# A change to a kernel

A Trainium2 kernel in raw Bass. Each change is traced through the code before it is run; then its result is given, and at the end why.

## The inputs

From the reference program:

~~~python
kernel_name = 'mk_perceiver_d1_seqx_r2_ca53b5'
~~~

The reference program's inputs, by name, type and shape:

~~~text
x: float32 [8, 64, 512]
ctx_1024: float32 [8, 1601, 512]
mask_BxS2_ik0: int32 [8, 1601]
L0_xattn_q_w: float32 [512, 512]
L0_xattn_q_b: float32 [512]
L0_xattn_k_w: float32 [512, 512]
L0_xattn_k_b: float32 [512]
L0_xattn_v_w: float32 [512, 512]
L0_xattn_v_b: float32 [512]
L0_attn_W_q: float32 [512, 512]
L0_ffn_gate_w: float32 [512, 8]
L0_ffn_gate_b: float32 [8]
L0_ffn_w1: float32 [8, 512, 2048]
L0_ffn_b1: float32 [8, 2048]
L0_ffn_w2: float32 [8, 2048, 512]
L0_ffn_b2: float32 [8, 512]
~~~

## The kernel

This version passes the check below. Parts that the changes do not touch are left out, as marked.

~~~python
from contextlib import ExitStack
import concourse.bass as bass
from concourse import mybir
ALU = mybir.AluOpType
ACT = mybir.ActivationFunctionType
AX = mybir.AxisListType
F32 = mybir.dt.float32
F32R = mybir.dt.float32r
BF16 = mybir.dt.bfloat16
I32 = mybir.dt.int32
U32 = mybir.dt.uint32
P = 128
BANK = 512
B, S, D = 8, 64, 512
LASTB = B - 1
T = B * S
TT = T // P
C = D // P
# ... lines 19 to 27 left out
E, F = 8, 2048
LASTE = E - 1
NP = F // 512
FC = 4
SLOTS = 192
ST = 2
TAIL = SLOTS - P
BLOCKS = -(-T // SLOTS)
CAP = BLOCKS * SLOTS
HI, LO_TAIL, LO_MAIN = slice(0, SLOTS), slice(SLOTS, SLOTS + TAIL), slice(SLOTS + TAIL, 2 * SLOTS)
SCALE = float(HD) ** -0.5
EPS = 1e-5
LOWEST = -3.0e38
def steps_of(last):
    steps = []
    for h in range(2):
        v = [("v", h, j) for j in range((KT + 1) // 2)]
        k = [] if h and last else [("k", 1 - h, j) for j in range(2 * NKC)]
        s = [[("s", 4 * h + 2 * i + rt, j) for j in (2 * u, 2 * u + 1) for rt in range(2)]
             for i in range(2) for u in range(2)]
        e = [("e", 4 * h + r, 0) for r in range(4)]
        t, w = [("t", 2 * h, 0)], [("w", 2 * h, 0), ("w", 2 * h + 1, 0)]
# ... lines 50 to 56 stand in the diff
            a = [("a", 0, j) for j in range(EARLY)]
            steps += k[:1] + a[:1] + k[1:2] + a[1:2] + k[2:3] + a[2:] + k[3:4] + [("l", 0, 0)] + k[4:5]
        else:
            steps += k[:5]
        steps += t + k[5:6] + w[:1] + k[6:] + w[1:]
    return steps
EARLY = TT - 1
EARLY_Q = 1
EARLY_B = 2 * EARLY
MINE = slice(0, EARLY * P)
STEPS = [steps_of(False), steps_of(True)]
ITEMS = [[s for s in steps if s[0] in "vskanq"] for steps in STEPS]
KV = [[s for s in items if s[0] in "kv"] for items in ITEMS]
NW = len(ITEMS[0])
NKV = len(KV[0])
FIRST_K = 2 * NKC
FIRST_C, REST_C = slice(0, C // 2), slice(C // 2, C)
# ... lines 74 to 81 stand in the diff
    return FILLED.index(name) + 1
def copied(name):
    return COPIED.index(name) + 1
def turns(step):
    if step[0] not in "tw":
# ... lines 87 to 113 left out
    last = j - PTD if j >= PTD else max(m for m in range(NPT) if m % PTD == j) - NPT
    return last + 1 + PTD
def layer(nc, x, ctxT, mask, qwT, kwT, vwT, wqT, bias3, v_b, gate_w, gate_b, w1, b1, w2, b2, out):
    with ExitStack() as top:
        def sem(name):
            return top.enter_context(nc.semaphore(name))
        def sb(stack, name, shape, dt):
            return stack.enter_context(nc.sbuf_tensor(name, shape, dt))
        x_rows = nc.dram_tensor("x_rows", (E * CAP, D), F32).ap()
        y_rows = nc.dram_tensor("y_rows", (LASTE * SLOTS, D), F32).ap()
        x_by_expert = x_rows.rearrange("(e s) d -> e s d", e=E)
        y_by_expert = y_rows.rearrange("(e s) d -> e s d", e=LASTE)
        work = [top.enter_context(nc.psum_tensor(f"work{i}", [P, BANK], F32)) for i in range(4)]
# ... lines 127 to 130 left out
        qT = sb(top, "qT", [P, C, T], F32)
# ... lines 132 to 135 left out
        xs = sb(top, "xs", [P, TT, D], F32)
        hn = sb(top, "hn", [P, TT, D], F32)
        with ExitStack() as m:
# ... lines 139 to 147 left out
            summed = sb(m, "summed", [P, 2 * P], F32)
# ... lines 149 to 154 left out
            xnT = sb(m, "xnT", [P, C, T], F32)
# ... lines 156 to 158 left out
        with ExitStack() as m:
            hT = sb(m, "hT", [P, C, T], F32)
            gT = sb(m, "gT", [P, C, T], F32)
# ... lines 162 to 175 left out
            idxf = sb(m, "idxf", [P, TT, 8], F32)
            iota_e = sb(m, "iota_e", [P, TT, E], F32)
            iota_s = sb(m, "iota_s", [P, SLOTS], F32)
            slot_id = sb(m, "slot_id", [P, BLOCKS, ST], F32)
            ones16 = sb(m, "ones16", [P, P], BF16)
            before = sb(m, "before", [P, P], BF16)
            wts = sb(m, "wts", [P, 4, TT], F32)
# ... lines 183 to 185 left out
            row_f = sb(m, "row_f", [P, 2, TT], F32)
            row_i = sb(m, "row_i", [P, 2, TT], U32)
            y_f = sb(m, "y_f", [P, 2, TT], F32)
            y_i = sb(m, "y_i", [P, 2, TT], U32)
            slot_f = sb(m, "slot_f", [P, 2, TT], F32)
            ours = sb(m, "ours", [P, 2, TT], F32)
            wk = sb(m, "wk", [P, 2, TT], F32)
# ... lines 193 to 195 left out
            total = sb(m, "total", [P, 4], F32)
# ... lines 197 to 199 left out
            cwT = sb(m, "cwT", [E, T], F32)
            placeT = sb(m, "placeT", [E, T], F32)
            place_e = sb(m, "place_e", [E, T], F32R)
# ... lines 203 to 205 left out
            xn = [sb(m, f"xn_{n}", [P, TT, D], F32R) for n in ("hi", "lo")]
            w1s = [sb(m, f"w1_{n}", [P, 2, C, 512], F32R) for n in ("hi", "lo")]
            hf = sb(m, "hf", [P, FC, SLOTS], F32)
# ... lines 209 to 211 left out
            hs = sb(m, "h", [P, 2, FC, 2 * SLOTS], F32R)
            xg = sb(m, "xg", [P, C, 2, SLOTS], F32R)
            pick = sb(m, "pick", [P, TT, SLOTS], F32R)
            put = sb(m, "put", [P, ST, T], F32R)
        wq2 = raw[:].rearrange("p a c n -> p (a c n)")[:, 0:C * D].rearrange("p (c n) -> p c n", c=C)
        vb = hn[:, TT - 1]
# ... lines 218 to 242 left out
        folded_done, att_rows = sem("low_rows_moved"), sem("attention_rows_ready")
        pt_full, pt_hi, pt_lo = sem("probabilities_transposed"), sem("probabilities_hi"), sem("probabilities_lo")
        pt_used = sem("probabilities_used")
        pv_free = sem("weighted_values_drained")
        mask_done = sem("mask_ready")
        att_over = sem("attention_over")
# ... lines 249 to 251 left out
        m_full, m_out = sem("mid_psum_full"), sem("mid_psum_copied")
        x_add, ln2 = sem("residual_added"), sem("residual_normalised")
        pre_done = sem("self_scores_ready")
        gate_diff, gate_exp = sem("gate_difference"), sem("gate_exponential")
        x_hi, x_lo = sem("moe_input_hi"), sem("moe_input_lo")
# ... lines 257 to 261 left out
        cw_done, cwT_done = sem("expert_weights_ready"), sem("expert_weights_transposed")
# ... lines 263 to 268 left out
        x_init, x_sent, ld_xr = sem("token_rows_initialised"), sem("token_rows_sent"), sem("expert_rows_loaded")
        base_done, rows_done, wk_done = sem("row_bases_ready"), sem("row_numbers_ready"), sem("row_weights_ready")
        y_main, y_low, y_sum = sem("output_rows_copied"), sem("output_low_lane_copied"), sem("output_tail_summed")
        y_stored, got = sem("output_rows_stored"), sem("output_rows_fetched")
# ... lines 273 to 279 stand in the diff
            return 0 if ph == 0 else 1 + E * (ph - 1) + e
        last_banks = [yb[2], yb[3], work[0], work[1]]
        block = top.enter_context(nc.Block())
        def own(eng, sem, value):
# ... lines 284 to 293 left out
        def _(sp):
# ... lines 295 to 323 left out
            sp.dma_start(xs[:], x.rearrange("(t p) d -> p t d", p=P)).then_inc(ld2[0], 16)
            sp.dma_start(vb, v_b.broadcast_to([P, D])).then_inc(ld2[0], 16)
            def first_rows(e):
                sp.dma_start(x_by_expert[e, 0:T], x).then_inc(x_init, 16)
                sp.dma_start(x_by_expert[e, T:CAP], x[0:CAP - T]).then_inc(x_init, 16)
# ... lines 329 to 334 left out
            first_rows(LASTE)
            sp.wait_ge(c_lo, NKC * B)
            sp.dma_start(wq2, wqT.rearrange("(c p) n -> p c n", p=P)).then_inc(ld2[1], 16)
            sp.wait_ge(w_free, count(LASTB, 1, ("v", 1, TPH - 1)))
            sp.dma_start(b1r[:], b1.rearrange("e (k j) -> (e k) j", j=P)).then_inc(ld2[4], 16)
# ... lines 340 to 356 left out
            def load_x(ph, e):
# ... lines 358 to 360 left out
                low, mid, high = ph * SLOTS, ph * SLOTS + P, (ph + 1) * SLOTS
                sp.dma_start(xrow[:, 0], src[:, low:mid, :].rearrange("o p d -> p (o d)")).then_inc(ld_xr, 16)
                sp.dma_start(xrow[0:TAIL, 1], src[:, mid:high, :].rearrange("o p d -> p (o d)")).then_inc(ld_xr, 16)
            def expert(ph, e, fresh=False, last=False):
                for p in range(NP):
                    if p < NP - 1:
                        load_w1(ph, e, p + 1, fresh and p == 0)
                    elif not last:
                        load_w1(ph, e + 1, 0)
                    load_w2(ph, e, p, fresh and p < 2)
                    if p == 1 and not last:
                        if fresh:
                            sp.wait_ge(x_sent, 16 * 2 * TT)
                        load_x(ph, e + 1)
            def experts(ph):
# ... lines 376 to 379 left out
                with nc.Fori(1, LASTE, engines=(mybir.EngineType.SP,), hint_back_edge=True) as e:
                    expert(ph, e)
                expert(ph, LASTE, last=True)
            experts(0)
            def crowded_experts(ph):
                experts(ph)
                if ph == BLOCKS - 1:
                    sp.wait_ge(y_out, TT * (scattered(ph, LASTE) + 2))
            overflow(sp, crowded_experts)
            for t in range(TT):
                sp.wait_ge(y_out, TT + t + 1)
                sp.dma_start(out[t * P:(t + 1) * P, :], xs[:, t]).then_inc(stored, 16)
            sp.wait_ge(stored, 16 * TT)
        @block.gpsimd
        def _(pool):
# ... lines 395 to 412 left out
            for t in range(TT):
                pool.tensor_tensor(xs[:, t], xs[:, t], vb, ALU.add).then_inc(vb_done, 1)
# ... lines 415 to 418 left out
            pool.sem_inc(att_over, 1)
            pool.wait_ge(att_over, 4)
# ... lines 421 to 425 left out
            pool.iota(slot_id[:], pattern=[[SLOTS, BLOCKS], [P, ST]], base=1, channel_multiplier=1,
                      allow_small_or_imprecise_dtypes=True).then_inc(zeroed, 1)
            pool.wait_ge(zeroed, 4)
            pool.tensor_scalar(slot_id[TAIL:P, :, 1], slot_id[TAIL:P, :, 1], -float(TAIL), None,
                               ALU.add).then_inc(zeroed, 1)
# ... lines 431 to 435 left out
            pool.iota(row_base[:], pattern=[[0, TT], [CAP, E]], base=-1, channel_multiplier=0,
                      allow_small_or_imprecise_dtypes=True).then_inc(base_done, 1)
            for t in range(TT):
                pool.wait_ge(x_hi, t + 1)
                pool.tensor_tensor(xn[1][:, t], hn[:, t], xn[0][:, t].bitcast(F32), ALU.subtract).then_inc(x_lo, 1)
            pool.wait_ge(rows_done, 1)
            pool.wait_ge(x_init, 16 * 2 * E)
            for k in range(2):
                for t in range(TT):
                    pool.indirect_dma_start(x_rows, bass.IndirectOffsetOnAxis(ap=row_i[:, k, t:t + 1], axis=0),
                                            hn[:, t], None).then_inc(x_sent, 16)
            for e in range(LASTE):
# ... lines 448 to 450 left out
                pool.dma_start(y_by_expert[e, P:SLOTS], y_out_rows[0:TAIL, 1]).then_inc(y_stored, 16)
            pool.wait_ge(wk_done, 1)
            pool.wait_ge(xg_full, 2)
            pool.wait_ge(y_stored, 32 * LASTE)
            for k in range(2):
                for t in range(TT):
                    pool.indirect_dma_start(got_rows[:, k, t], None, y_rows,
                                            bass.IndirectOffsetOnAxis(ap=y_i[:, k, t:t + 1], axis=0)).then_inc(got, 16)
        @block.scalar
        def _(act):
            def copy(dst, src, signal):
                act.activation(dst, src, ACT.Copy).then_inc(signal, 1)
            def ctx_hi(b, k):
                act.wait_ge(ld_raw[k % 2], 16 * (2 * b + k // 2 + 1))
                copy(cx[0][:, :, k * CC:(k + 1) * CC], raw[:, k % 2], c_hi)
            def root(o, ts):
                act.wait_ge(var_done, o)
                act.activation(stat[:, 44 + ts[0]:45 + ts[-1]], stat[:, 40 + ts[0]:41 + ts[-1]],
                               ACT.Sqrt).then_inc(root_done, 1)
            def key_hi(h, j, bank):
                k, m = j // 2, j % 2
                act.activation(kk[0][:, m, keys(k)], wide(work[bank], k), ACT.Identity,
                               bias=biasT[:, C + 2 * h + m:C + 2 * h + m + 1]).then_inc(kv_hi, 1)
            def kv_item(b, last, step):
                kind, h, j = step
                bank = bank_of(last, step)
                act.wait_ge(w_full, count(b, last, step))
                if kind == "k":
                    key_hi(h, j, bank)
                else:
                    n = min(2, KT - 2 * j)
                    src = by_pair((ptp if spare(step) else work)[bank], n)
                    dst = value_parts(vv, j, n)[0]
                    act.activation(dst[0], src[0], ACT.Copy)
                    copy(dst[1], src[1], kv_hi)
# ... lines 486 to 492 left out
            copy(biasT[:], pv[:, 0:3 * C], t_out)
            first = slice(0, D // 2)
            act.wait_ge(ld_kw0, 16)
            copy(kw[0][:, FIRST_C, first], kwraw[:, FIRST_C, first], kw0_hi)
            act.wait_ge(ld_c0, 16)
            copy(cx[0][:, FIRST_C, 0:CC], raw[:, 0, FIRST_C], c0_hi)
            act.wait_ge(ld_kw[0], 16)
            copy(kw[0][:, REST_C, first], kwraw[:, REST_C, first], w_hi)
            act.wait_ge(ld_raw[0], 16)
            copy(cx[0][:, REST_C, 0:CC], raw[:, 0, REST_C], c_hi)
# ... lines 503 to 505 left out
            root(1, range(TT))
            ctx_hi(0, 2)
            first_keys(range(2, 4))
            for c in range(C):
                act.wait_ge(t_full, c + 2)
                copy(xnT[:, c], yb[c][:], t_out)
# ... lines 512 to 515 left out
            copy(vw[0][:].rearrange("p (a b) n -> p a b n", a=2), vwraw, w_hi)
            for c in range(C):
                act.wait_ge(t_full, C + 2 + c)
                act.activation(qT[:, c], yb[c][:], ACT.Identity, bias=biasT[:, c:c + 1]).then_inc(q_done, 1)
                if c == 1:
                    act.wait_ge(ld_kw[1], 16)
                    copy(kw[0][:, :, D // 2:D], kwraw[:, :, D // 2:D], w_hi)
            first_keys(range(6, FIRST_K))
            def exponentials(b, r):
                act.wait_ge(nmx_done, 8 * b + r + 1)
                row = pr[:, r % 4, 0:LKP]
                total = rsum[:, b, r:r + 1] if isinstance(b, int) else rsum[:, bass.ds(b, 1), r]
                act.activation(row, row, ACT.Exp, bias=nmx[:, r:r + 1], accum_out=total).then_inc(exp_done, 1)
            def pt_item(b, j):
                act.wait_ge(pt_full, NPT * b + j + 1)
                act.wait_ge(pt_used, NPT * b + pt_before(j))
                n = min(2, KT - 2 * (j % TPH))
                copy(pt[:, j % PTD, 0:n, :, 0, :],
# ... lines 534 to 539 stand in the diff
            LAST_READ = {(CC * (k + 1) - 1) // (2 * P): k for k in range(NKC)}
            def body(b, last=False):
                for step in STEPS[last]:
                    kind, a, j = step
                    if kind in "kv":
                        kv_item(b, last, step)
                    if kind == "v" and a == 1 and j in LAST_READ and not last:
                        ctx_hi(b + 1, LAST_READ[j])
                    if kind == "e":
# ... lines 549 to 551 left out
                    if kind == "w":
                        fold(b, last, a)
                    if kind == "l":
                        root(2, range(EARLY))
# ... lines 556 to 559 left out
            act.sem_inc(att_over, 1)
            act.activation(stat[:, 60:61], ones[:, 0:1], ACT.Sqrt)
            def w1_part(ph, e, p, fresh=False):
                s, n = p % 2, e + E * ph
                act.wait_ge(ld_w1[s], 16 * (2 * n + p // 2 + 1))
                if not fresh:
                    act.wait_ge(h_full, FC * (NP * n + p - 1))
                copy(w1s[0][:, s], w1raw[:, s], w1_hi)
            def w2_part(ph, e, p, fresh=False):
                s, n = p % 2, e + E * ph
                act.wait_ge(ld_w2[s], 16 * (2 * n + p // 2 + 1))
                if not fresh:
                    act.wait_ge(p2_used, NP * n + p - 1)
                copy(w2s[0][:, s], w2raw[:, s], w2_hi)
            def first_weights(p):
                w1_part(0, 0, p, True)
                w2_part(0, 0, p, True)
            def turned(k, t, bank):
                act.wait_ge(m_full, filled(f"turn{k}_{t}"))
                copy(hT[:, :, t * P:(t + 1) * P], bank[:].rearrange("p (c n) -> p c n", c=C), m_out)
# ... lines 580 to 604 stand in the diff
                    copy(xg[:, 2 * i:2 * i + 2, 0], yb[2 + i][:, 0:2 * SLOTS].rearrange("p (c n) -> p c n", c=2), xg_hi)
            def outputs(ph, e):
                act.wait_ge(p2_used, NP * (e + E * ph + 1))
                o = scattered(ph, e)
                if not (isinstance(o, int) and o == 0):
                    act.wait_ge(y_put, TT * o)
                else:
                    act.wait_ge(y_stored, 32 * LASTE)
                for i in range(ST):
                    copy(ys[0][:, i], yb[i][:], y_hi)
            def output_rows(e):
# ... lines 616 to 618 left out
                copy(y_low_rows[0:TAIL], yb[1][TAIL:P, :], y_low)
                copy(y_out_rows[:, 0], yb[0][:], y_main)
            def expert(ph, e, fresh=False, first=False, last=False):
                n = e + E * ph
                def low_part(p, f):
                    c = FC * (NP * n + p) + f
                    act.wait_ge(h_full, c + 1)
                    if not (fresh and p == 0):
# ... lines 627 to 629 left out
                    act.activation(hf[:, f], work[f][:, SLOTS:2 * SLOTS], ACT.Identity, bias=bias).then_inc(h_part, 1)
                def hidden_hi(p, f):
                    act.wait_ge(h_sum, FC * (NP * n + p) + f + 1)
                    if f == 0 and not (fresh and p < 2):
                        act.wait_ge(p2_used, NP * n + p - 1)
                    act.activation(hs[:, p % 2, f, HI], hf[:, f], ACT.Relu).then_inc(h_hi, 1)
                for p in range(NP):
                    if p == NP - 1 and not last:
                        w1_part(ph, e + 1, 0)
                    if p < NP - 1 and not (fresh and p == 0):
                        w1_part(ph, e, p + 1)
                    if not (fresh and p < 2):
                        w2_part(ph, e, p)
# ... lines 643 to 654 left out
            def experts(ph):
                if ph:
                    w1_part(ph, 0, 0)
                gathered(E * ph)
                expert(ph, 0, ph == 0, first=True)
                with nc.Fori(1, LASTE, engines=(mybir.EngineType.Activation,), hint_back_edge=True) as e:
                    expert(ph, e)
                expert(ph, LASTE, last=True)
                outputs(ph, LASTE)
            act.wait_ge(gate_diff, 1)
            act.activation(wts[:, 1], wts[:, 0], ACT.Exp).then_inc(gate_exp, 1)
# ... lines 666 to 668 left out
        def _(pe):
# ... lines 670 to 676 left out
            def plain(dst, lhs, rhs, n=C):
                for c in range(n):
                    last = pe.matmul(dst, lhs(c), rhs(c), start=(c == 0), stop=(c == n - 1))
                return last
# ... lines 681 to 696 left out
            def score_pair(b, last, a, k):
# ... lines 698 to 701 left out
                for i, j in PASSES:
                    for rt in range(2):
                        rows = slice(2 * HD * rt, 2 * HD * (rt + 1))
                        ins = pe.matmul(wide(work[bank_of(last, both[rt])], k), qbd[i][rows, cc, :],
# ... lines 706 to 712 left out
            def turn_tile(t, bank):
                for c in range(C):
                    last = pe.transpose(bank[:, c * P:(c + 1) * P], hn[:, t, c * P:(c + 1) * P], ident[:])
                return last
            def early_query(m_, bank):
                return plain(bank[:, MINE], lambda c: wq2[:, c, m_ * P:(m_ + 1) * P], lambda c: hT[:, c, MINE])
            def item(b, last, step):
                kind, a, k = step
# ... lines 721 to 731 left out
                elif kind == "v":
                    value_item(a, k, bank)
                elif kind == "a":
                    pe.wait_ge(att_rows, 4 * EARLY_B)
                    turn_rows_of(k, bank).then_inc(w_full, 1)
                elif kind == "n":
                    pe.wait_ge(ln2, k + 1)
                    turn_tile(k, bank).then_inc(w_full, 1)
                elif kind == "q":
                    if k == 0:
                        pe.wait_ge(ld2[1], 16)
                        pe.wait_ge(w_free, count(b, last, ("n", 0, EARLY - 1)))
                    early_query(k, bank).then_inc(w_full, 1)
            READY = {(0, 0): ((kw0_hi, w_hi), (c0_hi, c_hi)), (0, 1): ((c0_lo, c_lo),), (1, 0): ((kw0_lo, w_lo),)}
            for m in range(2):
                for i, j in PASSES:
                    for c in range(C):
# ... lines 749 to 751 left out
                        last = pe.matmul(work[m][:, 0:KC], kw[i][:, c, m * P:(m + 1) * P], cx[j][:, c, 0:KC],
                                         start=(c == 0 and (i, j) == PASSES[0]), stop=(c == C - 1 and (i, j) == PASSES[-1]))
                last.then_inc(w_full, 1)
            for j in range(2, 4):
                key_item(0, 0, j, work[j])
# ... lines 757 to 762 left out
            for j in range(4, 6):
                pe.wait_ge(w_free, j - 3)
                key_item(0, 0, j, work[j % 4])
            pe.wait_ge(t_out, C + 1)
            pe.wait_ge(ld_qw, 16)
            for m_ in range(C):
                plain(yb[m_][:], lambda c: qwraw[:, c, m_ * P:(m_ + 1) * P],
                      lambda c: xnT[:, c]).then_inc(t_full, 1)
            for j in range(6, FIRST_K):
                pe.wait_ge(w_free, j - 3)
                key_item(0, 0, j, work[j % 4])
# ... lines 774 to 787 left out
            def weigh(b, last, j):
# ... lines 789 to 791 left out
                if first == 0 and sums is pv:
                    pe.wait_ge(pv_free, 4 * b + g + 1)
# ... lines 794 to 821 left out
            pe.sem_inc(att_over, 1)
            def self_scores(t, bank):
                plain(bank[:, 0:P], lambda c: hT[:, c, t * P:(t + 1) * P],
                      lambda c: gT[:, c, t * P:(t + 1) * P]).then_inc(m_full, 1)
            def self_values(t, bank):
                pe.wait_ge(pre_done, 2 * (t + 1))
                pe.matmul(bank[:], pre[:, t], hn[:, t], start=True, stop=True).then_inc(m_full, 1)
            def logits(t):
                pe.wait_ge(m_out, copied(f"turn1_{t}"))
                return plain(work[0][:, t * E:(t + 1) * E], lambda c: hT[:, c, t * P:(t + 1) * P], lambda c: gw[:, c])
            pe.wait_ge(w_free, count(LASTB, 1, ITEMS[1][-1]))
            early_query(1, work[0]).then_inc(m_full, 1)
            pe.wait_ge(pt_lo, NPT * B + PTD)
            pe.wait_ge(att_rows, 4 * B)
            turn_rows_of(EARLY, yb[0]).then_inc(m_full, 1)
            pe.wait_ge(ld2[4], 16)
            pe.wait_ge(pv_free, 4 * B)
# ... lines 839 to 868 stand in the diff
                for u in range(t + 1):
                    last = pe.matmul(work[1][:, t * E:(t + 1) * E], (before if u == t else ones16)[:], chosen[:, u],
                                     start=(u == 0), stop=(u == t))
            last.then_inc(m_full, 1)
# ... lines 873 to 875 left out
            last.then_inc(m_full, 1)
            def gather(n):
                pe.wait_ge(pick_done, TT * (n + 1))
                for c in range(C):
                    dst = yb[2 + c // 2][:, (c % 2) * SLOTS:(c % 2 + 1) * SLOTS]
                    for t in range(TT):
                        for i in range(2):
                            last = pe.matmul(dst, xn[i][:, t, c * P:(c + 1) * P], pick[:, t],
# ... lines 884 to 886 left out
            def turn_tokens(n):
                pe.wait_ge(ld_xr, 32 * n)
                for st, rows in ((0, P), (1, TAIL)):
                    for c in range(C):
                        dst = yb[2 + c // 2][:, (c % 2) * SLOTS + st * P:(c % 2) * SLOTS + st * P + rows]
# ... lines 892 to 894 left out
            def places(o):
# ... lines 896 to 921 left out
            def hidden(n, p, fresh=False):
# ... lines 923 to 926 left out
                for f in range(FC):
                    if not fresh:
                        pe.wait_ge(h_sum, FC * (NP * n + p) + f - 3)
                    for c in range(C):
                        pe.matmul(work[f][:, 0:2 * SLOTS], w1s[0][:, s, c, f * P:(f + 1) * P],
                                  xg[:, c].rearrange("p i n -> p (i n)"), start=c == 0, stop=False)
                        last = pe.matmul(work[f][:, 0:SLOTS], w1s[1][:, s, c, f * P:(f + 1) * P], xg[:, c, 0],
# ... lines 934 to 956 left out
            def biases():
                pe.wait_ge(cwT_done, 1)
                pe.wait_ge(ld2[5], 16)
                for t in range(TT):
                    pe.matmul(yb[t][:], cwT[:, t * P:(t + 1) * P], b2s[:], start=True, stop=True).then_inc(m_full, 1)
            def turn_rows():
                for t in range(TT):
                    last = pe.transpose(yb[2][0:E, t * P:(t + 1) * P], place[:, t, 0:E], ident[:])
                last.then_inc(m_full, 1)
# ... lines 966 to 968 left out
                last.then_inc(m_full, 1)
# ... lines 970 to 1009 left out
        def _(dve):
            steps = [0]
            def step(ins):
                ins.then_inc(chain, 1)
                steps[0] += 1
            def join():
                dve.wait_ge(chain, steps[0])
# ... lines 1017 to 1022 left out
            def layer_norm(src, dst, signal, o, ts=range(TT)):
                for t in ts:
                    step(dve.bn_aggr(mv[:, t], st[:, t]))
                join()
                v, root, y, z = (stat[:, c + ts[0]:c + 1 + ts[-1]] for c in (40, 44, 32, 48))
                dve.tensor_scalar(v, mv[:, ts[0]:ts[-1] + 1, 1], EPS, None, ALU.add).then_inc(var_done, 1)
                dve.wait_ge(root_done, o)
                for ins in (lambda: dve.reciprocal(y, root),
                            lambda: dve.tensor_tensor(z, y, y, ALU.mult),
                            lambda: dve.tensor_tensor(z, z, v, ALU.mult),
                            lambda: dve.tensor_scalar(z, z, -0.5, 1.5, ALU.mult, ALU.add),
                            lambda: dve.tensor_tensor(y, y, z, ALU.mult)):
                    step(ins())
                    join()
                for t in ts:
                    dve.tensor_scalar(dst[:, t], src[:, t], mv[:, t, 0:1], stat[:, 32 + t:33 + t],
                                      ALU.subtract, ALU.mult).then_inc(signal, 1)
            def convert_mask(b):
                dve.wait_ge(ld_mask, 16 * (b + 1))
                dve.tensor_scalar(negmask[:, 0:LK], pr[:, 0, 0:LK].bitcast(I32), 0.0, LOWEST,
                                  ALU.is_gt, ALU.mult).then_inc(mask_done, 1)
# ... lines 1044 to 1061 left out
            layer_norm(xin, xin, ln1, 1)
            def key_lo(h, j, bank):
# ... lines 1064 to 1066 left out
                dve.scalar_tensor_tensor(out=kk[1][:, m, sl], in0=wide(work[bank], k),
                                         scalar=biasT[:, col:col + 1], in1=kk[0][:, m, sl].bitcast(F32),
                                         op0=ALU.add, op1=ALU.subtract).then_inc(w_free, 1)
# ... lines 1070 to 1082 left out
            def row_weights(ts):
                bs = slice(2 * ts.start, 2 * ts.stop)
                dve.wait_ge(exp_done, 8 * bs.stop)
                for a in range(2):
                    for odd in range(2):
                        step(dve.tensor_copy(rtok[odd * S:(odd + 1) * S, ts.start:ts.stop, a:16:2],
                                             rsum[a * S:(a + 1) * S, bs.start + odd:bs.stop:2, :]))
                join()
                step(dve.reciprocal(rtok[:, ts.start:ts.stop], rtok[:, ts.start:ts.stop]))
                join()
            def scaled(t, bank):
                return dve.tensor_tensor(hn[:, t].rearrange("p (h d) -> p h d", d=HD),
                                         bank[:].rearrange("p (h d) -> p h d", d=HD),
                                         rtok[:, t].rearrange("p (h o) -> p h o", o=1).broadcast_to([P, 16, HD]), ALU.mult)
            def residual(t):
                step(dve.tensor_tensor(xs[:, t], xs[:, t], hn[:, t], ALU.add))
                join()
                statistics(xs, [t])
            def item(b, last, step):
                kind, a, k = step
                bank = (ptp if spare(step) else work)[bank_of(last, step)]
                if kind in "kv":
                    dve.wait_ge(kv_hi, NKV * b + FIRST_K + KV[last].index(step) + 1)
                if kind == "k":
                    key_lo(a, k, bank_of(last, step))
                elif kind == "v":
# ... lines 1109 to 1113 left out
                elif kind == "a":
# ... lines 1115 to 1119 left out
                elif kind == "n":
# ... lines 1121 to 1123 left out
                elif kind == "q":
                    dve.wait_ge(w_full, count(b, last, step))
                    dve.tensor_copy(gT[:, k, MINE], bank[:, MINE]).then_inc(w_free, 1)
                elif kind == "s":
                    own(dve, w_full, count(b, last, step))
                    sl = keys(k)
                    dve.tensor_tensor_reduce(pr[:, a % 4, sl], wide(bank, k), negmask[:, sl], SCALE, LOWEST,
                                             ALU.add, ALU.max, smx[:, a, k:k + 1]).then_inc(w_free, 1)
                    if k == NKC - 1:
# ... lines 1133 to 1136 left out
                        dve.tensor_scalar(nmx[:, a:a + 1], nmx[:, a:a + 1], 1024.0, 1 / 1024.0,
                                          ALU.mult, ALU.mult).then_inc(nmx_done, 1)
# ... lines 1139 to 1144 left out
            def group_out(b, last, g):
                own(dve, folded_done, 4 * b + g + 1)
                sums = sum_bank(last, g)
                for rt in range(2):
                    rows = slice(2 * HD * rt, 2 * HD * (rt + 1))
                    ins = dve.tensor_tensor(summed[rows], sums[rows, rt * 2 * P:(rt + 1) * 2 * P], folded[rows], ALU.add)
                ins.then_inc(pv_free, 1)
                dve.wait_ge(pv_free, 4 * b + g + 2)
                for a in range(HPC):
                    rows, cols = slice(HD * a, HD * (a + 1)), slice(S * (a % 2), S * (a % 2 + 1))
                    low = slice(P + S * (a % 2), P + S * (a % 2 + 1))
                    tok = slice(b * S, (b + 1) * S) if isinstance(b, int) else bass.ds(b * S, S)
                    ins = dve.tensor_tensor(qT[rows, g, tok], summed[rows, cols], summed[rows, low], ALU.add)
                ins.then_inc(att_rows, 1)
            def body(b, last=False):
                for step in STEPS[last]:
# ... lines 1161 to 1169 stand in the diff
                        dve.wait_ge(vb_done, TT)
# ... lines 1171 to 1176 stand in the diff
                        query_blocks(b, 1)
                    if step == ("s", 7, NKC - 1) and not last:
                        query_blocks(b + 1, 0)
                if not last:
# ... lines 1181 to 1193 left out
            dve.sem_inc(pv_free, 1)
# ... lines 1195 to 1199 left out
            dve.sem_inc(att_over, 1)
            dve.wait_ge(m_full, filled("att3"))
            step(scaled(EARLY, yb[0]))
            join()
            residual(EARLY)
            layer_norm(xs, hn, ln2, 3, range(EARLY, TT))
            def w1_part(n, p):
                s = p % 2
                dve.wait_ge(w1_hi, NP * n + p + 1)
                dve.tensor_tensor(w1s[1][:, s], w1raw[:, s], w1s[0][:, s].bitcast(F32),
                                  ALU.subtract).then_inc(w1_lo, 1)
            def w2_part(n, p):
                s = p % 2
                dve.wait_ge(w2_hi, NP * n + p + 1)
                dve.tensor_tensor(w2s[1][:, s], w2raw[:, s], w2s[0][:, s].bitcast(F32),
                                  ALU.subtract).then_inc(w2_lo, 1)
            def add(t, bank):
                dve.wait_ge(m_full, filled(f"own{t}"))
                step(dve.tensor_tensor(xs[:, t], xs[:, t], bank[:], ALU.add))
                join()
                statistics(xs, [t])
            def blocks(t, bank):
                dve.wait_ge(m_full, filled(f"pre{t}"))
# ... lines 1223 to 1239 stand in the diff
            step(dve.tensor_tensor(logit[:], work[0][:, 0:TT * E].rearrange("p (t e) -> p t e", t=TT), gb[:], ALU.add))
            join()
            for t in range(TT):
                step(dve.max(top8[:, t], logit[:, t]))
            join()
            for t in range(TT):
                step(dve.max_index(idx8[:, t], top8[:, t], logit[:, t]))
            dve.tensor_tensor(wts[:, 0], top8[:, :, 1], top8[:, :, 0], ALU.subtract).then_inc(gate_diff, 1)
            join()
            step(dve.tensor_copy(idxf[:], idx8[:]))
            join()
            for k in range(2):
                step(dve.tensor_tensor(best[:, k], iota_e[:], idxf[:, :, k:k + 1].broadcast_to([P, TT, E]),
                                       ALU.is_equal))
            join()
            dve.tensor_tensor(chosen[:], best[:, 0], best[:, 1], ALU.add).then_inc(chosen_done, 1)
            dve.wait_ge(m_full, filled("earlier"))
            dve.wait_ge(chosen_done, 1)
            dve.scalar_tensor_tensor(out=place[:, :, 0:E], in0=work[1][:, 0:TT * E].rearrange("p (t e) -> p t e", t=TT),
                                     scalar=1.0, in1=chosen[:], op0=ALU.add, op1=ALU.mult).then_inc(place_done, 1)
# ... lines 1260 to 1264 left out
            def gathered(n):
                for i in range(2):
                    dve.wait_ge(xg_hi, 2 * n + i + 1)
                    dve.tensor_tensor(xg[:, 2 * i:2 * i + 2, 1], yb[2 + i][:, 0:2 * SLOTS].rearrange("p (c n) -> p c n", c=2),
                                      xg[:, 2 * i:2 * i + 2, 0].bitcast(F32), ALU.subtract).then_inc(xg_lo, 1)
            def row(e):
                mine = ident[0:E, e:e + 1] if isinstance(e, int) else ident[0:E, bass.ds(e, 1)]
                dve.tensor_scalar(place_e[:], placeT[:], mine, None, ALU.mult).then_inc(row_done, 1)
# ... lines 1273 to 1277 left out
            def output_rows(e):
                dve.wait_ge(y_low, e + 1)
                dve.tensor_tensor(y_out_rows[0:TAIL, 1], yb[1][0:TAIL, :], y_low_rows[0:TAIL], ALU.add).then_inc(y_sum, 1)
            def add_rows():
                dve.wait_ge(wk_done, 1)
                dve.wait_ge(got, 16 * 2 * TT)
                for k in range(2):
                    for t in range(TT):
                        step(dve.scalar_tensor_tensor(out=xs[:, t], in0=got_rows[:, k, t], scalar=wk[:, k, t:t + 1],
                                                      in1=xs[:, t], op0=ALU.mult, op1=ALU.add))
                    join()
# ... lines 1289 to 1292 left out
            def add_outputs(o, e):
                dve.wait_ge(y_out, TT * (o + 1))
                for t in range(TT):
                    dve.wait_ge(y_put, TT * o + t + 1)
                    col = cw[:, t, e:e + 1] if isinstance(e, int) else cw[:, t, bass.ds(e, 1)]
                    src = last_banks[t] if isinstance(o, int) and o == 0 else yb[2 + t % 2]
                    dve.scalar_tensor_tensor(out=xs[:, t], in0=src[:], scalar=col, in1=xs[:, t],
                                             op0=ALU.mult, op1=ALU.add).then_inc(y_out, 1)
            def biases():
# ... lines 1302 to 1307 stand in the diff
                    dve.wait_ge(h_part, FC * (NP * n + p) + f + 1)
                    dve.tensor_tensor(hf[:, f], work[f][:, 0:SLOTS], hf[:, f], ALU.add).then_inc(h_sum, 1)
                def hidden_lo(p, f):
                    dve.wait_ge(h_hi, FC * (NP * n + p) + f + 1)
                    for lo, part in ((LO_MAIN, slice(0, P)), (LO_TAIL, slice(P, SLOTS))):
                        ins = dve.scalar_tensor_tensor(out=hs[:, p % 2, f, lo], in0=hf[:, f, part], scalar=0.0,
                                                       in1=hs[:, p % 2, f, part].bitcast(F32), op0=ALU.max,
                                                       op1=ALU.subtract)
                    ins.then_inc(h_lo, 1)
                for p in range(NP):
                    if p == NP - 1 and not last:
# ... lines 1319 to 1325 stand in the diff
                        if f == FC - 1 and p == NP - 1 and not last:
                            gathered(n + 1)
                        if f:
                            hidden_lo(p, f - 1)
                    hidden_lo(p, FC - 1)
                    if p == 0 and not first:
                        if ph:
                            outputs(scattered(ph, e) - 1)
# ... lines 1334 to 1339 stand in the diff
                    if p == 1 and (ph or last):
                        row(e)
                    if p == 2 and (ph or last):
                        puts(ph, scattered(ph, e))
                    if p == 3 and last and not ph:
                        add_rows()
            def experts(ph):
                if ph:
                    w1_part(E * ph, 0)
                    gathered(E * ph)
                expert(ph, 0, ph == 0, first=True)
                with nc.Fori(1, LASTE, engines=(mybir.EngineType.DVE,), hint_back_edge=True) as e:
                    expert(ph, e)
                expert(ph, LASTE, last=True)
                outputs(scattered(ph, LASTE))
                add_outputs(scattered(ph, LASTE), LASTE)
                dve.wait_ge(y_out, TT * (scattered(ph, LASTE) + 2))
            picks(0)
            dve.wait_ge(base_done, 1)
            step(dve.tensor_tensor(row_base[:], place[:, :, 0:E], row_base[:], ALU.add))
            join()
            for k in range(2):
                step(dve.tensor_tensor(row_sum[:, k], best[:, k], row_base[:], ALU.mult))
            join()
            step(dve.tensor_reduce(row_f[:], row_sum[:], AX.X, ALU.add))
# ... lines 1365 to 1371 stand in the diff
                step(dve.tensor_scalar(place[:, :, ph * E:(ph + 1) * E], place[:, :, 0:E], -float(ph * SLOTS), None,
                                       ALU.add))
            join()
            step(dve.reciprocal(wts[:, 2], wts[:, 0]))
            join()
            step(dve.tensor_tensor(wts[:, 3], wts[:, 1], wts[:, 2], ALU.mult))
            gathered(0)
            dve.wait_ge(m_full, filled("total"))
            step(dve.tensor_reduce(total[:, 0:1], yb[0][:, 0:E], AX.X, ALU.max))
            join()
            for k, dst in ((0, cw), (1, cw2)):
                step(dve.tensor_tensor(dst[:], best[:, k], wts[:, 2 + k].rearrange("p (t o) -> p t o", o=1)
                                       .broadcast_to([P, TT, E]), ALU.mult))
# ... lines 1385 to 1408 stand in the diff
    import numpy as np
    import concourse.bacc as bacc
    from concourse.bass_utils import run_bass_kernel_spmd
    def a(name):
# ... lines 1413 to 1415 left out
    arrays = {
        "x": a("x").reshape(T, D), "ctxT": ctxT, "mask": a("mask_BxS2_ik0"),
        "qwT": a("L0_xattn_q_w").T, "kwT": a("L0_xattn_k_w").T, "vwT": a("L0_xattn_v_w").T,
        "wqT": a("L0_attn_W_q").T,
# ... lines 1420 to 1422 left out
        "w1": a("L0_ffn_w1"), "b1": a("L0_ffn_b1"), "w2": a("L0_ffn_w2"), "b2": a("L0_ffn_b2"),
# ... lines 1424 to 1426 left out
    args = [nc.dram_tensor(n, v.shape, mybir.dt.from_np(v.dtype), kind="ExternalInput").ap()
            for n, v in arrays.items()]
    out = nc.dram_tensor("out", (T, D), F32, kind="ExternalOutput").ap()
# ... lines 1430 to 1432 left out
~~~

## The check

Each version is built for the chip and then run in the instruction-level simulator with its race detector on. The run must end, and the outputs must be finite and agree with the reference within bounds. A version can fail by a data race, a semaphore race, a deadlock, NaN or inf, wrong values, a read of memory that it has not written, or a refusal by the build. The simulator fills memory that was never written with NaN and refuses most reads of bytes that still belong to an earlier tile.

## Change 1, to the kernel above

~~~diff
--- before.py
+++ after.py
@@ -50,7 +50,7 @@
         steps += s[0] + v[0:2] + s[1] + e[0:1] + v[2:3] + e[1:2] + v[3:4] + s[2] + v[4:6] + s[3]
         if h and last:
             turned, queried = [("n", 0, j) for j in range(EARLY)], [("q", 0, m) for m in range(EARLY_Q)]
-            steps += v[6:] + e[2:] + turned + queried + t + w[:1] + w[1:]
+            steps += v[6:] + e[2:] + turned + t + queried + w
             continue
         steps += e[2:3] + v[6:] + e[3:]
         if last:
@@ -74,8 +74,8 @@
 NPT = 2 * (KT + 1)
 PTD = 3
 TPH = KT // 2 + 1
-FILLED = (["q0_1", "att3", "b1", "q0_2", "q0_3", "pre0", "pre1", "turn0_3", "pre2", "q1", "own0", "pre3", "own1", "own3",
-           "own2", "turn1_0", "turn1_1", "turn1_2", "turn1_3", "logits", "earlier", "total", "places", "weights",
+FILLED = (["q0_1", "att3", "b1", "q0_2", "q0_3", "turn0_3", "pre0", "pre1", "pre2", "own0", "own1", "own2", "q1", "pre3",
+           "own3", "turn1_0", "turn1_1", "turn1_2", "turn1_3", "logits", "earlier", "total", "places", "weights",
            "b2_0", "b2_1", "b2_2", "b2_3"])
 COPIED = [n for n in FILLED if n[:4] == "turn" or n[0] == "q" or n == "b1"]
 def filled(name):
@@ -273,7 +273,7 @@
         y_out = sem("expert_output_added")
         stored = sem("output_stored")
         yb = ptp + [pv]
-        turn_banks = [yb[2], work[2], yb[0], yb[1]]
+        turn_banks = [work[1], work[2], yb[2], work[3]]
         def sum_bank(last, g):
             return work[3] if last and g == 3 else pv
         def scattered(ph, e):
@@ -534,6 +534,8 @@
                      ptp[j % PTD][:, 0:n * 2 * P].rearrange("p (n r d) -> p n r d", n=n, r=2), pt_hi)
             def fold(b, last, g):
                 act.wait_ge(pt_used, NPT * b + TPH * (g + 1) + PTD)
+                if last and g == 3:
+                    act.wait_ge(pv_free, 4 * b + g + 1)
                 sums = sum_bank(last, g)
                 act.activation(folded[0:2 * HD, :], sums[2 * HD:P, 0:2 * P], ACT.Copy)
                 act.activation(folded[2 * HD:P, :], sums[0:2 * HD, 2 * P:4 * P], ACT.Copy).then_inc(folded_done, 1)
@@ -580,25 +582,31 @@
             def early_query(m_):
                 act.wait_ge(m_full, filled(f"q0_{m_}"))
                 copy(gT[:, m_, MINE], work[m_ - 1][:, MINE], m_out)
+            def tokens_hi(t):
+                act.wait_ge(ln2, TT + t + 1)
+                copy(xn[0][:, t], hn[:, t], x_hi)
+            act.wait_ge(att_over, 4)
+            w1_part(0, 0, 0, True)
             early_query(1)
             act.wait_ge(m_full, filled("b1"))
             copy(b1T[:], pv[:, 0:P], m_out)
             root(3, range(EARLY, TT))
             for m_ in range(2, C):
                 early_query(m_)
-            act.wait_ge(att_over, 4)
             turned(0, EARLY, yb[1])
-            w1_part(0, 0, 0, True)
+            w2_part(0, 0, 0, True)
+            first_weights(1)
+            root(4, range(EARLY))
             act.wait_ge(m_full, filled("q1"))
-            copy(gT[:, :, EARLY * P:T], yb[2][:].rearrange("p (c n) -> p c n", c=C), m_out)
-            w2_part(0, 0, 0, True)
-            root(4, range(TT))
-            for t in range(TT):
+            copy(gT[:, :, EARLY * P:T], work[3][:].rearrange("p (c n) -> p c n", c=C), m_out)
+            for t in range(EARLY):
+                tokens_hi(t)
+            for t in range(EARLY):
+                if t == EARLY - 1:
+                    root(5, range(EARLY, TT))
                 turned(1, t, turn_banks[t])
-            for t in range(TT):
-                act.wait_ge(ln2, TT + t + 1)
-                copy(xn[0][:, t], hn[:, t], x_hi)
-            first_weights(1)
+            turned(1, EARLY, turn_banks[EARLY])
+            tokens_hi(EARLY)
             def gathered(n):
                 for i in range(2):
                     act.wait_ge(xg_full, 2 * n + i + 1)
@@ -839,30 +847,31 @@
             pe.transpose(pv[:, 0:P], b1r[:], ident[:]).then_inc(m_full, 1)
             for m_ in range(2, C):
                 early_query(m_, work[m_ - 1]).then_inc(m_full, 1)
-            pe.wait_ge(m_out, copied("q0_3"))
-            self_scores(0, work[0])
-            self_scores(1, work[1])
             pe.wait_ge(ln2, TT)
             turn_tile(EARLY, yb[1]).then_inc(m_full, 1)
-            self_scores(2, work[2])
+            pe.wait_ge(m_out, copied("q0_3"))
+            for t in range(EARLY):
+                self_scores(t, work[t])
+            self_values(0, yb[0])
+            self_values(1, yb[3])
+            self_values(2, yb[2])
             pe.wait_ge(m_out, copied("turn0_3"))
             for m_ in range(C):
-                last = plain(yb[2][:, m_ * P:(m_ + 1) * P], lambda c: wq2[:, c, m_ * P:(m_ + 1) * P],
+                last = plain(work[3][:, m_ * P:(m_ + 1) * P], lambda c: wq2[:, c, m_ * P:(m_ + 1) * P],
                              lambda c: hT[:, c, EARLY * P:T])
             last.then_inc(m_full, 1)
-            self_values(0, yb[0])
             pe.wait_ge(m_out, copied("q1"))
-            self_scores(3, yb[1])
-            self_values(1, yb[3])
-            self_values(3, work[1])
-            self_values(2, work[0])
-            for t in range(TT):
+            self_scores(EARLY, yb[1])
+            self_values(EARLY, yb[1])
+            for t in range(EARLY):
                 pe.wait_ge(ln2, TT + t + 1)
                 turn_tile(t, turn_banks[t]).then_inc(m_full, 1)
             pe.wait_ge(ld2[2], 16)
-            for t in range(TT):
-                last = logits(t)
-            last.then_inc(m_full, 1)
+            for t in range(EARLY):
+                logits(t)
+            pe.wait_ge(ln2, TT + EARLY + 1)
+            turn_tile(EARLY, turn_banks[EARLY]).then_inc(m_full, 1)
+            logits(EARLY).then_inc(m_full, 1)
             pe.wait_ge(zeroed, 7)
             pe.wait_ge(chosen_done, 1)
             for t in range(TT):
@@ -1161,9 +1170,9 @@
                     kind, a, j = step
                     for i in turns(step):
                         pt_item(b, i)
-                    if kind == "w":
-                        if last and a == 2:
-                            row_weights(range(EARLY, TT))
+                    if kind == "w" and not (last and a == 2):
+                        if last and a == 3:
+                            group_out(b, last, 2)
                         group_out(b, last, a)
                     if kind == "a" and j == 0:
                         dve.wait_ge(att_rows, 4 * EARLY_B)
@@ -1171,6 +1180,8 @@
                         row_weights(range(EARLY))
                     if kind == "l":
                         layer_norm(xs, hn, ln2, 2, range(EARLY))
+                    if kind == "q":
+                        row_weights(range(EARLY, TT))
                     if kind in "vskanq":
                         item(b, last, step)
                     if step == ("s", 3, NKC - 1):
@@ -1223,17 +1234,17 @@
                 for a in range(2):
                     r = slice(S * a, S * (a + 1))
                     dve.tensor_copy(pre[r, t, r], bank[r, r]).then_inc(pre_done, 1)
+            w1_part(0, 0)
             dve.wait_ge(zeroed, 7)
             for t in range(EARLY):
                 blocks(t, work[t])
-            w1_part(0, 0)
             add(0, yb[0])
+            add(1, yb[3])
+            add(2, yb[2])
+            layer_norm(xs, hn, ln2, 4, range(EARLY))
             blocks(EARLY, yb[1])
-            add(1, yb[3])
-            add(3, work[1])
-            add(2, work[0])
-            layer_norm(xs, hn, ln2, 4)
-            w2_part(0, 0)
+            add(EARLY, yb[1])
+            layer_norm(xs, hn, ln2, 5, range(EARLY, TT))
             dve.wait_ge(ld2[3], 16)
             dve.wait_ge(m_full, filled("logits"))
             dve.tensor_copy(ones_e[:], ones[0:E, :]).then_inc(placeT_done, 1)
@@ -1302,6 +1313,25 @@
                 for t in range(TT):
                     dve.wait_ge(m_full, filled(f"b2_{t}"))
                     dve.tensor_tensor(xs[:, t], xs[:, t], yb[t][:], ALU.add).then_inc(y_out, 1)
+            def places_and_weights():
+                dve.wait_ge(m_full, filled("places"))
+                step(dve.tensor_copy(placeT[:], yb[2][0:E, :]))
+                dve.wait_ge(m_full, filled("weights"))
+                dve.tensor_copy(cwT[:], yb[3][0:E, :]).then_inc(cwT_done, 1)
+                chosen_e = idxf[:, :, 0:2].rearrange("p t k -> p k t")
+                step(dve.scalar_tensor_tensor(out=slot_f[:], in0=chosen_e, scalar=-float(CAP), in1=row_f[:],
+                                              op0=ALU.mult, op1=ALU.add))
+                step(dve.tensor_scalar(ours[:], chosen_e, float(LASTE), None, ALU.is_lt))
+                join()
+                step(dve.scalar_tensor_tensor(out=ours[:], in0=slot_f[:], scalar=float(SLOTS), in1=ours[:],
+                                              op0=ALU.is_lt, op1=ALU.mult))
+                step(dve.scalar_tensor_tensor(out=y_f[:], in0=chosen_e, scalar=float(SLOTS), in1=slot_f[:],
+                                              op0=ALU.mult, op1=ALU.add))
+                join()
+                step(dve.tensor_tensor(wk[:], wts[:, 2:4], ours[:], ALU.mult))
+                step(dve.tensor_tensor(y_f[:], y_f[:], ours[:], ALU.mult))
+                join()
+                dve.tensor_copy(y_i[:], y_f[:]).then_inc(wk_done, 1)
             def expert(ph, e, fresh=False, first=False, last=False):
                 n = e + E * ph
                 def summed_up(p, f):
@@ -1319,7 +1349,7 @@
                         w1_part(n + 1, 0)
                     if p < NP - 1 and not (fresh and p == 0):
                         w1_part(n, p + 1)
-                    if not (fresh and p < 2):
+                    if not (fresh and p == 0):
                         w2_part(n, p)
                     for f in range(FC):
                         summed_up(p, f)
@@ -1334,6 +1364,7 @@
                         else:
                             output_rows(e - 1)
                     if p == 0 and isinstance(n, int) and n == 0:
+                        places_and_weights()
                         biases()
                     if p == 1 and ph and not first:
                         add_outputs(scattered(ph, e) - 1, e - 1)
@@ -1365,7 +1396,6 @@
             join()
             dve.tensor_copy(row_i[:], row_f[:]).then_inc(rows_done, 1)
             w1_part(0, 1)
-            w2_part(0, 1)
             dve.wait_ge(gate_exp, 1)
             step(dve.tensor_scalar(wts[:, 0], wts[:, 1], 1.0, None, ALU.add))
             for ph in range(1, BLOCKS):
@@ -1385,24 +1415,7 @@
             join()
             dve.tensor_tensor(cw[:], cw[:], cw2[:], ALU.add).then_inc(cw_done, 1)
             dve.tensor_scalar(crowded[:], total[:, 0:1], float(SLOTS), None, ALU.is_gt).then_inc(flag_done, 1)
-            dve.wait_ge(m_full, filled("places"))
-            step(dve.tensor_copy(placeT[:], yb[2][0:E, :]))
-            dve.wait_ge(m_full, filled("weights"))
-            dve.tensor_copy(cwT[:], yb[3][0:E, :]).then_inc(cwT_done, 1)
-            chosen_e = idxf[:, :, 0:2].rearrange("p t k -> p k t")
-            step(dve.scalar_tensor_tensor(out=slot_f[:], in0=chosen_e, scalar=-float(CAP), in1=row_f[:],
-                                          op0=ALU.mult, op1=ALU.add))
-            step(dve.tensor_scalar(ours[:], chosen_e, float(LASTE), None, ALU.is_lt))
-            join()
-            step(dve.scalar_tensor_tensor(out=ours[:], in0=slot_f[:], scalar=float(SLOTS), in1=ours[:],
-                                          op0=ALU.is_lt, op1=ALU.mult))
-            step(dve.scalar_tensor_tensor(out=y_f[:], in0=chosen_e, scalar=float(SLOTS), in1=slot_f[:],
-                                          op0=ALU.mult, op1=ALU.add))
-            join()
-            step(dve.tensor_tensor(wk[:], wts[:, 2:4], ours[:], ALU.mult))
-            step(dve.tensor_tensor(y_f[:], y_f[:], ours[:], ALU.mult))
-            join()
-            dve.tensor_copy(y_i[:], y_f[:]).then_inc(wk_done, 1)
+            w2_part(0, 0)
             experts(0)
             overflow(dve, experts)
 def kernel(**inputs):
~~~

### Trace

1. Inventory, in diff order.
 - `steps_of`: in the last batch, `t` moves before `queried`.
 - `FILLED`: new order of the mid-section fills.
 - `turn_banks`: now work[1], work[2], yb[2], work[3].
 - ACT `fold`: new `pv_free` wait for the last g == 3.
 - ACT mid section: `att_over` wait and w1 slot 0 come first; w2 slot 0 and `first_weights(1)` come before `root(4)`; q1 is read from work[3]; new `tokens_hi` and `root(5)`.
 - PE mid section: reordered to match.
 - DVE body: `group_out(2)` moves into step w3, `row_weights` into step q.
 - DVE mid section: two layer norms (4 and 5).
 - New `places_and_weights`, called in expert 0 at p == 0. `w2_part(0, 1)` moves to p == 1, `w2_part(0, 0)` to just before `experts(0)`.

2. Do the PE increments match `FILLED`? PE issues q0_1 (work[0]), att3 (yb[0]), b1 (pv), q0_2, q0_3, turn0_3, pre0..2, own0..2, q1, pre3, own3, turn1_0..2, turn1_3, logits. `logits(0..2)` carry no increment. That is the list exactly. `COPIED` becomes q0_1, b1, q0_2, q0_3, turn0_3, q1, turn1_0..3, and ACT increments `m_out` in that order.

3. Attention tail. Without `group_out(2)` between w2 and w3 on DVE, can ACT's `fold(3)` overwrite `folded` while DVE still reads it? The new wait is `pv_free >= 4b+4`. `pv_free` starts at 1, since `group_out` waits for 4b+g+2 after its own increment, so group 2 brings it to 4b+4. The increment sits on the last add that reads `folded`. The overwrite is ordered.

4. Does that wait close a cycle? DVE at w3 runs its `pt_item`s and then `group_out(2)`, which needs `folded_done` 4b+3 from ACT's w2 step. ACT's fold(2) waits only on `pt_used`. PE for group 3 accumulates into work[3], and its printed `pv_free` wait applies only when `sums is pv`. DVE's `pt_item`s need ACT's copies. The ACT lines just before `if kind == "w"` are partly unseen, but a fold that waits `pt_used` up to TPH*4+PTD must already follow those copies. No cycle is visible.

5. `summed` is written by group 3 after group 2's reads on the same engine, and the Vector queue is strict FIFO. The Trainium skill (VectorE: DVE Perf Modes) warns about same-engine read-after-write; here the read-after-write is guarded by the `pv_free` wait inside `group_out`, and the remaining pair is write-after-read. `row_weights(range(EARLY, TT))` at q waits `exp_done` 64. All `e` steps precede q in ACT's order, so it is met. `rtok` is first needed by `scaled(EARLY, yb[0])`.

6. pv is next written by b1, after `pv_free >= 32`. That is 4·7+2+2, so group 2 has drained. work[3] is next written by q1, after `att_rows >= 32` was waited for att3, so group 3 has drained.

7. ACT start of the mid section. `w1s` reuses attention memory, so the write must follow all engines. `att_over >= 4` now stands before `w1_part(0, 0, 0, True)`. The DVE lines just before its `sem_inc(att_over, 1)` are left out; Pool's writes into this stack rest on the same count.

8. Loads. SP issues load_w1(1), load_w2(0), load_w1(2), load_w2(1), then waits for `x_sent`. ACT's `first_weights(1)` needs load_w2(1), which stands behind load_w1(2), and that reuses raw slot 0 and needs DVE's `w1_part(0, 0)`. Does DVE reach it? It follows layer_norm 3, whose `root(3)` ACT issues earlier, and it now precedes `blocks`. It needs `w1_hi` 1, ACT's first copy. Satisfied without `root(4)`. The bodies of the load functions are left out.

9. Mid-section waits. turn0_3 needs `ln2 >= 4`: layer_norm 3 with `root(3)`. ACT reaches `root(3)` after q0_1 and b1, which PE issues without waiting on `m_out`. `self_scores(0..2)` overwrite work[0..2] after `m_out` reaches q0_3. `self_values(0..2)` need `pre_done` 2, 4, 6 from `blocks`. q1 needs turn0_3 copied. pre3 overwrites yb[1] after q1 is copied, which implies turn0_3 too. own3 overwrites yb[1] after `pre_done >= 8`, both block reads done.

10. Layer norm 4: `add(2)` has waited own2, so PE's reads of hn[:, 0..2] in own0..2 are over before they are rewritten. `root(4, range(3))` meets var_done 4. ACT then copies q1, runs `tokens_hi(0..2)` at ln2 5..7, turned 0 and 1, then `root(5)` at var_done 5. DVE reaches that after pre3 and own3, which need only the q1 copy. hn[:, 3] is rewritten after own3. No cycle.

11. Turn banks. work[1] and work[2]: the pre1 and pre2 reads are covered by `pre_done`, the q0 copies by `m_out`. yb[2]: own2 is read by `add(2)` before ln2 5. work[3]: q1 copied. `logits(t)` waits copied turn1_t, and `earlier` in work[1] follows that. Logits groups share work[0] but each finishes before the next starts, so the whole-bank clearing of `has_written` described in the skill's PSUM page breaks no open sum.

12. `hidden(0, 0)` fresh writes work[0..3]: turn1_1 and turn1_3 are covered by the `m_out` waits in logits, work[0] by `chosen_done`, work[1] by DVE's place step.

13. `places_and_weights` after the p = 0 loop: yb[2] and yb[3] hold the rows longer. PE's `biases` waits `cwT_done`, raised after both copies in DVE order, so it cannot overwrite early. Could PE issue `biases` before `hidden(0, 0)` and so deadlock with `summed_up`? The calling order is left out. DVE's own `biases()` already sat after that loop, which suits hidden first. Names: row_f, idxf and wts remain live; Pool's `wk_done` is simply later. The call is gated by `isinstance(n, int) and n == 0`, so the chain count rises once, outside `Fori`.

14. w2: `fresh and p == 0` skips only `w2_part(0, 0)`, done just before `experts(0)`. p = 1 now runs `w2_part(0, 1)`, once. SP's load_w2(2) needs slot 0 consumed, satisfied before the experts. load_w1(3) needs `w1_part(0, 1)`, kept. DVE at p = 1 first takes w1 p = 2, whose load needs only slot 0. `w2_lo` counts stay in order.

15. Weighing. No printed line shows an unordered access or a cycle. The riskiest new access is fold(3)'s write to `folded`, closed by `act.wait_ge(pv_free, 4 * b + g + 1)`. What remains is the unseen PE order around `biases`, the SP load waits, and the bank of step q now that `t` precedes it. The forecast is a pass.

Verdict before the run: it passes the check (chance of passing: 75 in 100).

### Result

The version failed with a data race.

~~~text
RaceCondition: Single-core race (core 0)
WRITE(summed) without proper synchronization with prior op READ(summed) which is DVE instruction #1596, but this WRITE is only synchronized with DVE instructions through #1595.
Prior Instruction I-16887 : DVE TensorTensor wait:S[weighted_values_drained]>=32 out=[dt.float32@qT_set+1472:[[2048, 32], [1, 64]]] in=[dt.float32@summed_set:[[256, 32], [1, 64]], dt.float32@summed_set+128:[[256, 32], [1, 64]]] op=AluOpType.add 
Current Instruction I-16892 : DVE TensorTensor wait:S[low_rows_moved]>=32 out=[dt.float32@summed_set:[[256, 64], [1, 256]]] in=[dt.float32@work3_set:[[512, 64], [1, 256]], dt.float32@folded_set:[[256, 64], [1, 256]]] op=AluOpType.add 
~~~

## Why change 1 failed

Another version passed the same check. Against the failing version:

~~~diff
--- before.py
+++ after.py
@@ -573,9 +573,6 @@
                 if not fresh:
                     act.wait_ge(p2_used, NP * n + p - 1)
                 copy(w2s[0][:, s], w2raw[:, s], w2_hi)
-            def first_weights(p):
-                w1_part(0, 0, p, True)
-                w2_part(0, 0, p, True)
             def turned(k, t, bank):
                 act.wait_ge(m_full, filled(f"turn{k}_{t}"))
                 copy(hT[:, :, t * P:(t + 1) * P], bank[:].rearrange("p (c n) -> p c n", c=C), m_out)
@@ -595,7 +592,7 @@
                 early_query(m_)
             turned(0, EARLY, yb[1])
             w2_part(0, 0, 0, True)
-            first_weights(1)
+            w1_part(0, 0, 1, True)
             root(4, range(EARLY))
             act.wait_ge(m_full, filled("q1"))
             copy(gT[:, :, EARLY * P:T], work[3][:].rearrange("p (c n) -> p c n", c=C), m_out)
@@ -607,6 +604,7 @@
                 turned(1, t, turn_banks[t])
             turned(1, EARLY, turn_banks[EARLY])
             tokens_hi(EARLY)
+            w2_part(0, 0, 1, True)
             def gathered(n):
                 for i in range(2):
                     act.wait_ge(xg_full, 2 * n + i + 1)
@@ -1173,6 +1171,7 @@
                     if kind == "w" and not (last and a == 2):
                         if last and a == 3:
                             group_out(b, last, 2)
+                            dve.wait_ge(att_rows, 4 * b + 3)
                         group_out(b, last, a)
                     if kind == "a" and j == 0:
                         dve.wait_ge(att_rows, 4 * EARLY_B)
~~~

In step w3 of the last batch, DVE now runs `group_out(b, last, 2)` directly before `group_out(b, last, 3)`. Group 2 increments `pv_free` on its last write of `summed`, waits for 4·7+2+2 = 32, then reads `summed` in the adds into `qT`. Only the last of those adds increments, on `att_rows`. Group 3's own wait is `folded_done` 28+4 = 32. ACT's fold(3) raises it after `pv_free >= 32`, which covers DVE only as far as the group 2 write, likely #1595. The read I-16887 is #1596, so the write I-16892 is not ordered after it.

Before the change, step w3's `pt_item` work stood between the two groups. Likely its later DVE signal passed through PE and ACT's `pt_used` wait into `folded_done` and so covered the reads.

`dve.wait_ge(att_rows, 4 * b + 3)` waits for 31, reached when group 2's last read completes. It truly orders the pair.

The deciding rule is the message's: in-order issue of two DVE compute instructions does not order a write after a read. The chip is likely unharmed. By the Trainium skill's held() model (VectorE page), a write back to quadrant 0 after outputs in later quadrants starts only when every earlier Vector instruction has finished. That is a model, and this case was not run on a chip.

The trace in hindsight. Step 5 reached the exact pair, `summed` written by group 3 after group 2's reads, and closed it with "the Vector queue is strict FIFO". FIFO order was taken for completion order. The step never asked which semaphore tells DVE that the reads are done. The printed `group_out` shows it: `.then_inc(pv_free, 1)` precedes the reads, `ins.then_inc(att_rows, 1)` follows them, and between the two calls DVE waits on no `att_rows` value. The kernel's own `dve.wait_ge(pv_free, 4 * b + g + 2)` after a same-engine write, and its `join()` calls, already showed that completion is made explicit.

Step 3 correctly traced the new fold wait for `folded`, but did not carry the same wait on to `summed`, where it reaches only the write. Step 4 noted that w3's `pt_item`s now run before `group_out(2)`. It tested that only for a cycle and did not list the ordering lost when nothing separates the two groups. Step 15 then said that no printed line shows an unordered access and named the write to `folded` as the riskiest, although the unordered pair on `summed` stands in the printed `group_out`.

To carry over. When a change makes two uses of one scratch buffer adjacent on the same engine, find the semaphore raised by the last read of the first use and the wait that covers it before the next write. Between two Vector compute instructions, queue order does not satisfy this checker.
